# A change to a kernel

A Trainium2 kernel in Tile. Each change is traced through the code before it is run; then its result is given, and at the end why.

## The inputs

From the reference program:

~~~python
kernel_name = 'mk_decoder_postln_d2_seqx_r4_4b9cbd'
~~~

The reference program's inputs, by name, type and shape:

~~~text
x: float32 [8, 256, 256]
ctx_768: float32 [8, 77, 192]
L0_attn_Wq: float32 [256, 256]
L0_attn_Wk: float32 [256, 256]
L0_attn_Wv: float32 [256, 512]
L0_attn_Wg: float32 [256, 512]
L0_attn_gk_w1: float32 [256, 16]
L0_attn_gk_w2: float32 [16, 256]
L0_attn_gk_b2: float32 [256]
L0_attn_g_norm_w: float32 [128]
L0_attn_Wo: float32 [512, 256]
L0_xattn_Wq: float32 [256, 256]
L0_xattn_bq: float32 [256]
L0_xattn_Wkv: float32 [512, 192]
L0_xattn_bkv: float32 [512]
L0_xattn_Wo: float32 [256, 256]
L0_xattn_bo: float32 [256]
L0_ffn_Wg: float32 [256, 8]
L0_ffn_W1: float32 [8, 256, 512]
L0_ffn_W2: float32 [8, 256, 512]
L0_ffn_W3: float32 [8, 512, 256]
L1_attn_Wq: float32 [256, 256]
L1_attn_bq: float32 [256]
L1_attn_Wk: float32 [256, 256]
L1_attn_bk: float32 [256]
L1_attn_Wv: float32 [256, 256]
L1_attn_bv: float32 [256]
L1_attn_Wo: float32 [256, 256]
L1_attn_bo: float32 [256]
L1_xattn_Wq: float32 [256, 256]
L1_xattn_bq: float32 [256]
L1_xattn_Wk: float32 [192, 256]
L1_xattn_bk: float32 [256]
L1_xattn_Wv: float32 [192, 256]
L1_xattn_bv: float32 [256]
L1_xattn_Wo: float32 [256, 256]
L1_xattn_bo: float32 [256]
L1_ffn_gate_w: float32 [8, 256]
L1_ffn_w1: float32 [8, 256, 256]
L1_ffn_b1: float32 [8, 256]
L1_ffn_w2: float32 [8, 256, 256]
L1_ffn_b2: float32 [8, 256]
~~~

## The kernel

This version passes the check below. Parts that the changes do not touch are left out, as marked.

~~~python
from contextlib import ExitStack
import numpy as np
import concourse.bass as bass
import concourse.tile as tile
from concourse import mybir
from concourse._compat import with_exitstack
from concourse.masks import make_identity
F32 = mybir.dt.float32
BF16 = mybir.dt.bfloat16
I32 = mybir.dt.int32
AF = mybir.ActivationFunctionType
ALU = mybir.AluOpType
AX = mybir.AxisListType
PSUM = bass.MemoryType.PSUM
P = 128
B, S, D = 8, 256, 256
NT = B * S
NC = NT // P
NG = NT // 512
KV, DC = 77, 192
H, DH = 16, 16
GH, DV = 4, 128
NE = 8
FF = 512
CAP = int(1.25 * NT / NE)
NB0 = 2 * NT // P + NE - 1
NBS = 2 * NT // P + NE // 2
NS = -(-CAP // P)
NB1 = NE * NS
EPS = 1e-5
BIG = 1e30
# ... lines 32 to 36 left out
def decoder_kernel(ctx: ExitStack, tc: tile.TileContext, a, out):
    nc = tc.nc
    cpool = ctx.enter_context(tc.tile_pool(name="const", bufs=1))
    small = ctx.enter_context(tc.tile_pool(name="small", bufs=4))
    ps = ctx.enter_context(tc.tile_pool(name="ps", bufs=8, space=PSUM))
    dram = ctx.enter_context(tc.tile_pool(name="dram", bufs=1, space=bass.MemoryType.DRAM))
    def mm(dst, pairs):
        n = len(pairs)
        for i, (l, r) in enumerate(pairs):
            nc.tensor.matmul(dst, l, r, start=(i == 0), stop=(i == n - 1))
    def load(pool, name, src, shape, pattern=None, eng=None, **kw):
# ... lines 48 to 50 left out
    def load_k(pool, name, src, n, eng=None):
        return load(pool, name, src, [P, src.shape[0] // P, n], "(c p) n -> p c n", p=P, eng=eng)
    def load_192(pool, name, src, n, eng=None):
# ... lines 54 to 57 left out
    def load_row(pool, name, src):
# ... lines 59 to 62 left out
    def load_col(pool, name, src, eng=None):
# ... lines 64 to 68 left out
    ones = cpool.tile([P, P], F32, tag="ones", name="ones")
# ... lines 70 to 82 left out
    def moments(b, y):
        st = small.tile([P, 2, 6], F32, tag="st2", name="st2")
        mv = small.tile([P, 2, 2], F32, tag="mv2", name="mv2")
        rs = small.tile([P, 2], F32, tag="rs2", name="rs2")
        nm = small.tile([P, 2], F32, tag="nm2", name="nm2")
        for c in range(2):
            nc.vector.bn_stats(st[:, c, :], y[:, c, :])
        for c in range(2):
            nc.vector.bn_aggr(mv[:, c, :], st[:, c, :])
        nc.gpsimd.tensor_scalar(rs, mv[:, :, 1], EPS, None, ALU.add)
        nc.gpsimd.tensor_tensor(rs, rs, mhalf[:, 0:2], ALU.pow)
        nc.gpsimd.tensor_scalar(nm, mv[:, :, 0], -1.0, None, ALU.mult)
        nc.gpsimd.tensor_tensor(nm, nm, rs, ALU.mult)
        waiting[b] = y, rs, nm
    def norm(b):
        y, rs, nm = waiting.pop(b)
        for c in range(2):
            nc.scalar.activation(
                x[:, 2 * b + c, :], y[:, c, :], AF.Identity, bias=nm[:, c:c + 1], scale=rs[:, c:c + 1]
            )
# ... lines 103 to 106 left out
    def keep_rate(n):
        p = ps.tile([P, 512], F32, tag="ps", name="p_none")
        for i in range(n):
            nc.tensor.matmul(p[:, 0:P], ident, ident, start=True, stop=True)
    def turn_batch(b):
        pt = ps.tile([P, 2, 2, P], F32, tag="ps", name="pt_x")
# ... lines 113 to 124 left out
        with tc.manual_schedule(engines=ORDERED):
# ... lines 126 to 131 left out
    def gla(late_loads):
        back = ExitStack()
        bw = back.enter_context(tc.tile_pool(name="gla_bw", bufs=1, side="right", reuse_waits="tile"))
        bk = back.enter_context(tc.tile_pool(name="gla_bk", bufs=2, side="right", reuse_waits="tile"))
        front = ExitStack()
        wp = front.enter_context(tc.tile_pool(name="gla_w", bufs=1, reuse_waits="tile"))
        gp = front.enter_context(tc.tile_pool(name="gla_g", bufs=2, reuse_waits="tile"))
        wk = front.enter_context(tc.tile_pool(name="gla_wk", bufs=2, reuse_waits="tile"))
        w1 = wp.tile([P, 2, 32], F32, tag="w1", name="w1")
        w2 = wp.tile([64, 256], F32, tag="w2", name="w2")
        one = wp.tile([64, 1], F32, tag="one", name="one")
# ... lines 143 to 164 left out
        def kept(pool, shape, tag, value, n=2):
            r = []
            for i in range(n):
                t = pool.tile(shape, F32, tag=f"{tag}{i}", name=f"{tag}{i}")
                (nc.gpsimd if len(made) % 2 else nc.vector).memset(t, value)
                made.append(t)
                r.append(t)
            return r
# ... lines 173 to 176 left out
        qT, kT, v, gate, bT, po_, on, near_ = {}, {}, {}, {}, {}, {}, {}, {}
        def turn_in(b):
            pt = ps.tile([P, 2, 2, P], F32, tag="ps", name="pt_in")
# ... lines 180 to 186 left out
                p = ps.tile([P, 2, S], F32, tag="ps", name="p_" + name)
# ... lines 188 to 196 left out
            p = ps.tile([P, 2, S], F32, tag="ps", name="p_r")
# ... lines 198 to 203 left out
            z = ps.tile([P, 2, S], F32, tag="ps", name="p_z")
# ... lines 205 to 212 left out
        def two(b, l):
# ... lines 214 to 217 left out
        def decay(b):
            e, _ = ez.pop(b)
# ... lines 220 to 253 left out
            p = ps.tile([P, 512], F32, tag="ps", name="p_v")
# ... lines 255 to 266 left out
            p = ps.tile([P, 512], F32, tag="ps", name="p_g")
            mm(p, [(xt(dc, 2 * b + c), wg[:, dc, :]) for dc in range(2)])
            nc.scalar.activation(gate[b][:, c, :], p, AF.Silu)
        def near(b, c):
            p = near_[b, c] = [ps.tile([P, 2, NEAR, 32], F32, tag="ps", name="p_near") for _ in range(2)]
# ... lines 272 to 301 left out
        def far(b, c):
            p = [ps.tile([P, 2, 2, P], F32, tag="ps", name="p_far") for _ in range(2)]
# ... lines 304 to 327 left out
            po = ps.tile([P, GH, DV], F32, tag="ps", name="p_o")
# ... lines 329 to 343 left out
            on[b, c] = bk.tile([P, GH, DV], F32, tag="on", name="on")
# ... lines 345 to 349 left out
        def turn(b, c):
            o = on.pop((b, c))
            pt = ps.tile([P, GH, P], F32, tag="ps", name="pt_o")
# ... lines 353 to 357 left out
            py = ps.tile([P, 2, D], F32, tag="ps", name="p_y")
# ... lines 359 to 394 left out
        def first():
            p = ps.tile([P, 512], F32, tag="ps", name="p_first")
            for i in range(4):
                nc.tensor.transpose(p[:, i * P:(i + 1) * P], ident, ident)
            t = small.tile([P, 1], F32, tag="first", name="first")
# ... lines 400 to 417 left out
    class Steps:
        def __init__(self, w, mxs, wk, bk, clamp=None):
# ... lines 420 to 429 left out
            p = ps.tile([P, S], F32, tag="ps", name="p_q")
# ... lines 431 to 442 left out
            p = ps.tile([P, 2, P], BF16, tag="ps", name="p_mx")
# ... lines 444 to 455 left out
        def keep(self, b, h, pv):
# ... lines 457 to 466 left out
                pt = ps.tile([P, H, 32], F32, tag="ps", name="pt_u")
# ... lines 468 to 485 left out
        def turn(self, b):
            o = self.o[b]
            pt = ps.tile([P, 2, 2, P], F32, tag="ps", name="pt_o")
# ... lines 489 to 497 left out
            py = self.py[b] = ps.tile([P, 2, D], F32, tag="ps", name="p_y")
# ... lines 499 to 502 left out
    def xcontext(w, ctxT, es):
        wkk, bk, wv, bv = w[2:6]
# ... lines 505 to 509 left out
            p = ps.tile([P, 4, KV], F32, tag="ps", name="p_k")
# ... lines 511 to 523 left out
            p = ps.tile([P, D], F32, tag="ps", name="p_v")
# ... lines 525 to 537 left out
    def xattn(w, given, clamp, route, es):
        context, keys, vals = given
        wk = es.enter_context(tc.tile_pool(name="x_wk", bufs=2, reuse_waits="tile"))
        st = Steps(w, max_buffers(wk), wk, wk, clamp)
        def maxima(b, c):
            tiles = [ps.tile([P, 4, KV], F32, tag="ps", name="p_s") for _ in range(4)]
# ... lines 544 to 553 left out
        def weigh(b, t):
            tiles = [ps.tile([P, 2, S], F32, tag="ps", name="p_st") for _ in range(4)]
            for i in range(2):
                for j in range(4):
                    r = slice(32 * j, 32 * j + 32)
                    nc.tensor.matmul(
                        tiles[j][0:KV, i, :], keys[r, t, b, i, :], st.qT[b][r, t, :],
                        start=(i == 0), stop=False, skip_group_check=True,
                    )
            st.shift(b, tiles, t, KV)
            e = weights[b, t] = wk.tile([P, 4, 2, S], F32, tag="e", name="e", bufs=2)
            for i, p in enumerate(tiles):
                nc.scalar.activation(
                    e[0:KV, i].rearrange("p i q -> p (i q)"), p[0:KV].rearrange("p i q -> p (i q)"), AF.Exp
                )
# ... lines 569 to 572 left out
            pv = ps.tile([P, 2, S], F32, tag="ps", name="p_pv")
# ... lines 574 to 580 left out
        if clamp is None:
            return [
# ... lines 583 to 601 left out
                *route(0, 1),
                (st.divide, 0),
                *route(1, 1),
                *route(2, 1),
            ], [
                (st.turn, -1),
                (st.project, -1),
                (st.settle, -1),
                *route(1, 1)[0:1],
                *route(2, 1)[0:1],
                (norm, -1),
                (turn_batch, -1),
                *route(0, 1)[0:1],
# ... lines 615 to 629 stand in the diff
            (clip, 0, 0),
            (maxima, 1, 0),
            (average, 0, 0),
            (clip, 0, 1),
            (maxima, 1, 1),
            (average, 0, 1),
# ... lines 636 to 676 stand in the diff
        tk = es.enter_context(tc.tile_pool(name="s_tk", bufs=2, side="right", reuse_waits="tile"))
        kvp = fs.enter_context(tc.tile_pool(name="s_kv", bufs=1, side="right", reuse_waits="tile"))
        wk = fs.enter_context(tc.tile_pool(name="s_wk", bufs=2, side="right", reuse_waits="tile"))
        st = Steps(w, max_buffers(kvp), wk, tk)
        vals = []
        for i in range(2):
            v = kvp.tile([P, 2, H, 32], F32, tag=f"vals{i}", name=f"vals{i}")
            nc.gpsimd.memset(v[:, :, :, DH:32], 1.0)
            vals.append(v)
        kTs, weights = {}, {}
        def keys(b, h):
            if h == 0:
                kTs[b] = wk.tile([P, 2, 2, S], F32, tag="kT", name="kT")
            p = ps.tile([P, S], F32, tag="ps", name="p_k")
# ... lines 691 to 697 left out
            p = ps.tile([P, 2, D], F32, tag="ps", name="p_v")
# ... lines 699 to 707 left out
            tiles = [ps.tile([P, 2, S], F32, tag="ps", name=name) for _ in range(4)]
# ... lines 709 to 728 left out
        def weigh(b, t, c):
            tiles = [ps.tile([P, 2, S], F32, tag="ps", name="p_st") for _ in range(4)]
            o = slice((1 - c) * P, (2 - c) * P)
            for i in range(2):
                for j in range(4):
                    r = slice(32 * j, 32 * j + 32)
                    nc.tensor.matmul(
                        tiles[j][:, i, :], kTs[b][r, t, i, c * P:(c + 1) * P], st.qT[b][r, t, :],
                        start=(i == 0), stop=False, skip_group_check=True,
                    )
            st.shift(b, tiles, t, P)
            for i, p in enumerate(tiles):
                e = wk.tile([P, 2, S], F32, tag="e", name="e", bufs=18)
                nc.scalar.activation(
                    e.rearrange("p i q -> p (i q)"), p.rearrange("p i q -> p (i q)"), AF.Exp
                )
                nc.gpsimd.affine_select(
                    out=e[:, :, o], in_=e[:, :, o], compare_op=ALU.is_ge, fill=0.0, base=0,
                    pattern=[[0, 2], [2 * c - 1, P]], channel_multiplier=1 - 2 * c,
                )
                weights[b, t, i, c] = e
# ... lines 750 to 753 left out
            pv = ps.tile([P, 2, S], F32, tag="ps", name="p_pv")
# ... lines 755 to 761 left out
        return [
# ... lines 763 to 779 left out
            (norm, -1),
            (values, 1),
            (maxima, 1, 0, 1),
            (norm, 2),
# ... lines 784 to 789 left out
            (st.divide, 0),
            (add, 3),
        ]
# ... lines 793 to 799 stand in the diff
            self.acc = self.kept([NC + 1, NE], "acc", BF16)
            nc.vector.memset(self.acc[:, 0, :], 0.0)
            self.p = {}
            self.row = self.kept([2, NC], "row", BF16)
            self.blk = self.kept([2, NC], "blk")
            if layer:
                self.table = self.kept([NB1], "table")
# ... lines 807 to 812 stand in the diff
            return self.pool.tile([P, *shape], dtype, tag=tag, name=tag)
        def temp(self, shape, tag, dtype=F32, **kw):
            return self.work.tile([P, *shape], dtype, tag=tag, name=tag, **kw)
        def chunks(self, b):
            if b < B - 2:
# ... lines 818 to 824 stand in the diff
        def logits(self, b):
            cs = self.chunks(b)
            if cs is None:
                return
            n = cs.stop - cs.start
            p = ps.tile([P, 512], F32, tag="ps", name="p_l")
            for c in range(n):
                mm(p[:, c * NE:(c + 1) * NE], [(xt(dc, cs.start + c), self.wg[:, dc, :]) for dc in range(2)])
            pl = p[:, 0:n * NE].rearrange("p (c e) -> p c e", e=NE)
            lg = self.lg[:, cs, :]
            if self.layer:
                sm = self.temp([4], "sm")[:, 0:n]
                nc.vector.tensor_reduce(sm, pl, AX.X, ALU.max)
# ... lines 838 to 841 left out
        def rank(self, b):
            cs = self.chunks(b)
            if cs is None:
                return
            n = cs.stop - cs.start
            lg = self.lg[:, cs, :]
            if self.layer:
                sm = self.temp([4], "sum")[:, 0:n]
                nc.vector.tensor_reduce(sm, lg, AX.X, ALU.add)
                nc.vector.reciprocal(sm, sm)
                nc.vector.tensor_tensor(lg, lg, sm.unsqueeze(2).broadcast_to([P, n, NE]), ALU.mult)
# ... lines 853 to 870 stand in the diff
            if cs is None:
                return
            n = cs.stop - cs.start
            p = self.p[b] = ps.tile([P, 512], F32, tag="ps", name="p_rank")
            pairs = [
                (upper, self.sel[:, cs, :].rearrange("p c e -> p (c e)")),
                (onesb, self.acc[:, cs, :].rearrange("p c e -> p (c e)")),
            ]
            if self.layer:
                pairs.append((onesb[0:1, :], capb[0:1, 0:n * NE]))
            mm(p[:, 0:n * NE], pairs)
        def place(self, b):
            cs = self.chunks(b)
            if cs is None:
                return
            n = cs.stop - cs.start
            p = self.p.pop(b)
            pos = p[:, 0:n * NE].rearrange("p (c e) -> p c e", e=NE)
            if self.layer:
                far = self.temp([4, NE], "far")[:, 0:n]
                last = caps[:, 1, 0:NE].unsqueeze(1).broadcast_to([P, n, NE])
                nc.vector.tensor_tensor(far, pos, last, ALU.is_ge)
                nc.vector.scalar_tensor_tensor(far, far, 8192.0, pos, ALU.mult, ALU.add)
                pos = far
            t = self.temp([2, n, NE], f"t{n}")
            q = self.temp([2, n], f"q{n}")
            for k in range(2):
                nc.vector.tensor_tensor(t[:, k], self.m[:, k, cs, :], pos, ALU.mult)
            nc.vector.tensor_reduce(q, t, AX.X, ALU.add)
            row, blk = self.row[:, :, cs], self.blk[:, :, cs]
            bi = self.temp([2, n], f"bi{n}", I32)
            nc.vector.tensor_scalar(blk, q, 1.0 / P, 1.0 / 256 - 0.5, ALU.mult, ALU.add)
            nc.vector.tensor_copy(bi, blk)
# ... lines 904 to 917 stand in the diff
                )
            else:
                oh = self.oh[:, :, cs, :]
            shape = [P, 2, n, P]
            nc.vector.tensor_tensor(
                oh, iotab.unsqueeze(1).unsqueeze(1).broadcast_to(shape), row.unsqueeze(3).broadcast_to(shape),
                ALU.is_equal,
            )
        def enter(self, b):
            cs = self.chunks(b)
            if cs is None or not self.layer:
                return
            oh, ob = self.oh.pop(b), self.ob.pop(b)
            p = ps.tile([P, 512], F32, tag="ps", name="p_tok")
            mm(p[:, 0:2 * NB1], [
                (oh[:, k, c, :], ob[:, k, c].rearrange("p i n -> p (i n)"))
                for k in range(2) for c in range(cs.stop - cs.start)
            ])
            nc.vector.scalar_tensor_tensor(
                self.table, p[:, NB1:2 * NB1], float(P), self.table, ALU.mult, ALU.add
            )
            nc.vector.tensor_tensor(self.table, self.table, p[:, 0:NB1], ALU.add)
        def choose(self):
# ... lines 941 to 976 stand in the diff
            y, rs, nm = waiting.pop(b)
            o = self.temp([2, D], "plain", bufs=2)
            for c in range(2):
                nc.scalar.activation(o[:, c, :], y[:, c, :], AF.Identity, bias=nm[:, c:c + 1], scale=rs[:, c:c + 1])
            self.given.append(nc.sync.dma_start(
                out=out[S * b:S * (b + 1), :].rearrange("(c p) d -> p c d", p=P), in_=o
            ))
    def routing(route):
        def steps(i, late):
            return [
# ... lines 987 to 994 stand in the diff
        return iota[:, 1:1 + 2 * NC].rearrange("p (c k) -> p k c", k=2)[:, :, cs]
    def gather(out, table, index):
        nc.gpsimd.indirect_dma_start(
            out=out, out_offset=None, in_=table,
            in_offset=bass.IndirectOffsetOnAxis(ap=index, axis=0),
        )
    def scatter(table, index, rows, sent):
        s = nc.gpsimd.indirect_dma_start(
            out=table, out_offset=bass.IndirectOffsetOnAxis(ap=index, axis=0), in_=rows, in_offset=None,
        )
        for other in sent:
            tc.declare_no_dep(s.ins, other.ins, reason="no two slots go to one place")
        sent.append(s)
    def load_back(z, rows, sent):
        s = nc.sync.dma_start(out=z, in_=rows)
        for other in sent:
            tc.add_manual_dep(
                s.ins, other.ins.name,
                mybir.DependencyInfo(mybir.DependencyClass.Sync, mybir.DependencyReason.DATA),
                reason="any block may have written these rows",
# ... lines 1015 to 1034 left out
    def ffn0(r, w1, w2, w3, ys, dump, meanwhile):
        rows = r.rows.rearrange("c k p d -> (c k p) d")
        with ExitStack() as es:
            es.enter_context(tc.manual_schedule(engines=ORDERED - {mybir.EngineType.Pool}))
            gp = es.enter_context(tc.tile_pool(name="f_g", bufs=1, reuse_waits="tile"))
            wk = es.enter_context(tc.tile_pool(name="f_wk", bufs=3, reuse_waits="tile"))
            p = ps.tile([P, 512], F32, tag="ps", name="p_cnt")
            mm(p[:, 0:NE], [(onesb, r.acc[:, NC, :])])
            over = gp.tile([P, NE, NC], F32, tag="over", name="over")
# ... lines 1044 to 1049 left out
            before = gp.tile([P, NE, NE], F32, tag="before", name="before")
# ... lines 1051 to 1061 left out
            pt = ps.tile([P, 512], F32, tag="ps", name="p_tok")
            for k in range(2):
                ob = gp.tile([P, NC, NB0], BF16, tag="ob", name="ob")
                o2 = gp.tile([P, NC, 2, NB0], BF16, tag=f"o2{k}", name="o2")
# ... lines 1066 to 1080 left out
            tok = gp.tile([P, NB0], I32, tag="tok", name="tok")
            dst = gp.tile([P, NB0], I32, tag="dst", name="dst")
            none = gp.tile([P, NB0], F32, tag="none", name="none")
# ... lines 1084 to 1089 left out
            bi = gp.tile([P, NB0], I32, tag="bei", name="bei")
# ... lines 1091 to 1114 left out
                pt = ps.tile([P, 512], F32, tag="ps", name="pt_g")
# ... lines 1116 to 1122 left out
                u = ps.tile([P, FF], F32, tag="ps", name="p_u")
                v = ps.tile([P, FF], F32, tag="ps", name="p_v")
# ... lines 1125 to 1136 left out
                pt = ps.tile([P, 512], F32, tag="ps", name="pt_h")
# ... lines 1138 to 1142 left out
            def output(i):
                hT, e = hTs.pop(i)
                y = ps.tile([P, D], F32, tag="ps", name="p_y")
                for f in range(4):
                    nc.tensor.matmul(
                        y, hT[:, f * P:(f + 1) * P], w3[:, bass.ds(e * (4 * D) + f * D, D)],
# ... lines 1149 to 1151 left out
                nc.vector.tensor_copy(yo, y)
                scatter(ys, dst[:, i:i + 1], yo, sent)
            def blocks(first, end):
                for i in range(first - 4, end + 1):
# ... lines 1156 to 1163 stand in the diff
            blocks(0, NBS)
            n = nc.values_load(used[0:1, 0:1], min_val=1, max_val=NB0)
            with tc.If(n > NBS):
                blocks(NBS, NB0)
            return wgt, sent
    def ffn1(r, b1, b2, b1r, w1, w2, ys, dump):
        rows = r.rows.rearrange("c k p d -> (c k p) d")
        with ExitStack() as es:
# ... lines 1172 to 1195 stand in the diff
                for k, b in ((0, b1r), (1, b2.rearrange("p e d -> p (e d)"))):
                    nc.tensor.matmul(
                        p[:, k, :], ones[0:1, :], b[0:1, bass.ds(e * D, D)],
                        start=(k == 0), stop=False, skip_group_check=True,
                    )
                sums.append(p)
            def into(k, i, lT, w):
                for f in range(2):
                    nc.tensor.matmul(
                        sums[i][:, k, :], lT[:, f, :], w[:, bass.ds(e * (2 * D) + f * D, D)],
                        start=False, stop=(f == 1), skip_group_check=True,
                    )
            def turned(t, name):
                pt = ps.tile([P, 512], F32, tag="ps", name="pt_" + name)
                for f in range(2):
                    nc.tensor.transpose(pt[:, f * P:(f + 1) * P], t[:, f * P:(f + 1) * P], ident)
                tT = wk.tile([P, 2, P], F32, tag=name + "T", name=name + "T")
                (nc.scalar.copy if name == "h" else nc.vector.tensor_copy)(
                    tT, pt[:, 0:2 * P].rearrange("p (k t) -> p k t", k=2)
# ... lines 1215 to 1248 stand in the diff
                st = small.tile([P, 6], F32, tag="st1", name="st1")
                mv = small.tile([P, 2], F32, tag="mv1", name="mv1")
                rs = small.tile([P, 1], F32, tag="rs1", name="rs1")
                nc.vector.scalar_tensor_tensor(y, sums[i][:, 1, :], wts[i][:, 0:1], own[i], ALU.mult, ALU.add)
# ... lines 1253 to 1255 left out
                nc.gpsimd.tensor_tensor(rs, rs, mhalf[:, 0:1], ALU.pow)
                ends.append((y, mv, rs))
            fixed = []
            for i, (y, mv, rs) in enumerate(ends):
                nc.vector.tensor_scalar(y, y, mv[:, 0:1], rs, ALU.subtract, ALU.mult)
                s = nc.gpsimd.indirect_dma_start(
# ... lines 1262 to 1271 stand in the diff
                s.ins, other.ins.name,
# ... lines 1273 to 1286 stand in the diff
            nc.vector.tensor_tensor(r.lg, r.lg, r.keep.unsqueeze(1).broadcast_to([P, NC, NE]), ALU.mult)
            t = gp.tile([P, 2, NC, NE], F32, tag="t", name="t")
            for k in range(2):
                nc.vector.tensor_tensor(t[:, k], r.m[:, k], r.lg, ALU.mult)
            nc.vector.tensor_reduce(wgt, t, AX.X, ALU.add)
            sent = []
            for e in range(NE):
                xg = wk.tile([P, 2, NS * P], F32, tag="xgT", name="xgT")
                for i in range(NS):
                    g = wk.tile([P, D], F32, tag="xg", name="xg", bufs=6)
                    gather(g, rows, src[:, NS * e + i:NS * e + i + 1])
                    pt = ps.tile([P, 512], F32, tag="ps", name="pt_g")
# ... lines 1299 to 1305 left out
                    u = ps.tile([P, NS * P], F32, tag="ps", name="p_u")
                    mm(u, [(w1[:, e, dc, f * P:(f + 1) * P], xg[:, dc, :]) for dc in range(2)])
                    nc.scalar.activation(hT[:, f, :], u, AF.Silu, bias=b1[:, e, f:f + 1])
                for i in range(NS):
                    y = ps.tile([P, D], F32, tag="ps", name="p_y")
                    yo = wk.tile([P, D], F32, tag="yo", name="yo", bufs=6)
                    mm(y, [(hT[:, f, i * P:(i + 1) * P], w2[:, e, f, :]) for f in range(2)])
                    nc.vector.tensor_tensor(yo, y, b2[:, e, :], ALU.add)
                    scatter(ys, dst[:, NS * e + i:NS * e + i + 1], yo, sent)
            for b in range(B):
                z = wk.tile([P, 4, D], F32, tag="z", name="z")
                load_back(z, returned(ys, 2)[b], sent)
                y = wk.tile([P, 2, D], F32, tag="yc", name="yc")
                for c in range(2):
                    m = 2 * b + c
                    for k in range(2):
                        nc.vector.scalar_tensor_tensor(
# ... lines 1323 to 1333 stand in the diff
        return (
            load_k(pool, n + "wq", a[n + "_Wq"], D, eng), bq,
            lk(pool, n + "wk", a[n + "_Wk"], D, eng), load_col(pool, n + "bk", a[n + "_bk"], eng),
            lk(pool, n + "wv", a[n + "_Wv"], D, eng), load_row(pool, n + "bv", a[n + "_bv"]),
            load_k(pool, n + "wo", a[n + "_Wo"], D, eng), load_row(pool, n + "bo", a[n + "_bo"]),
        )
# ... lines 1340 to 1347 left out
    ys = dram.tile([2 * NT + P * NB0, D], F32, tag="ys", name="ys")
    right, early = ExitStack(), ExitStack()
    with tc.tile_pool(name="x0_w", bufs=1) as xw:
# ... lines 1351 to 1364 left out
        ctxT, tri, wg0, wg1, b1, iota, tid, dump, caps, half = (
# ... lines 1366 to 1370 left out
        identb, onesb, upper, iotab = (
# ... lines 1372 to 1374 left out
        for t, src in (
            (identb, ident), (onesb, ones), (upper, lent["upper"]), (iotab, iota), (capb[:, 0:2 * NE], caps[:, 0, :]),
            (capb[:, 2 * NE:4 * NE], caps[:, 0, :]),
        ):
# ... lines 1379 to 1394 left out
            run(round_of(last_steps, B) + round_of(last_steps, B + 1))
    late = ctx.enter_context(tc.tile_pool(name="late_w", bufs=1, reuse_waits="tile"))
    with tc.tile_pool(name="ffn0_w", bufs=1, side="right", reuse_waits="tile") as fw:
# ... lines 1398 to 1413 stand in the diff
        fs = ExitStack()
        steps = self_attn(w_s1, masks, *combine(ys, sent, wgt, ck), w_x1[7], right, fs)
        xs = ExitStack()
        context, *given = xcontext(w_x1, ctxT, xs)
# ... lines 1418 to 1425 left out
        steps, last_steps = xattn((*w_x1[:7], None), (None, *given), 10000.0, routing(lambda: r1), xs)
# ... lines 1427 to 1431 left out
        fw = right.enter_context(tc.tile_pool(name="ffn1_w", bufs=1, side="right", reuse_waits="tile"))
# ... lines 1433 to 1438 left out
        b2 = fw.tile([P, NE, D], F32, tag="b2", name="b2")
# ... lines 1440 to 1448 left out
def _constants():
# ... lines 1450 to 1452 left out
    near = [s == r]
    for w in WIDTHS[:NEAR - 1]:
        near.append((s // (2 * w) == r // (2 * w)) & (s % (2 * w) < w) & (r % (2 * w) >= w))
    far = np.stack([np.where(f, np.float32(-BIG), np.float32(0)) for f in (t > u, t < u)], 1)
# ... lines 1457 to 1471 left out
def _laid_out(inputs):
# ... lines 1473 to 1482 left out
    order = np.arange(H).reshape(2, 2, 4).transpose(0, 2, 1).reshape(H)
    for n in ("L0_xattn", "L1_xattn", "L1_attn"):
# ... lines 1485 to 1487 left out
        bk = a[n + "_bk"].reshape(H, DH)
# ... lines 1489 to 1494 left out
def kernel(**inputs):
# ... lines 1496 to 1498 left out
    arrays, args = {}, {}
    for name, v in _laid_out(inputs).items():
        arrays[f"in_{name}"] = v
        args[name] = nc.dram_tensor(f"in_{name}", v.shape, mybir.dt.from_np(v.dtype), kind="ExternalInput").ap()
    out = nc.dram_tensor("out_0", (NT, D), F32, kind="ExternalOutput").ap()
# ... lines 1504 to 1507 left out
~~~

## The check

Each version is built for the chip and then run in the instruction-level simulator with its race detector on. The run must end, and the outputs must be finite and agree with the reference within bounds. A version can fail by a data race, a semaphore race, a deadlock, NaN or inf, wrong values, a read of memory that it has not written, or a refusal by the build. The simulator fills memory that was never written with NaN and refuses most reads of bytes that still belong to an earlier tile. Tile gives a tile its slot at its first write; tiles of one tag take their slots in the order in which the code first writes them, while other ready work may be reordered; a deadlock over slots is found when the kernel is built.

## Change 1, to the kernel above

~~~diff
--- before.py
+++ after.py
@@ -615,15 +615,13 @@
                 *route(1, 1)[1:2],
                 *route(2, 1)[1:2],
             ]
-        (store, _), (enter, _) = route(0, 2)
-        (count, _), (logits, _) = route(1, 2)
-        (place, _), (rank, _) = route(2, 2)
-        plain, give, choose, rate = route(3, 0)
+        (store, _), (logits, _), (rank, _) = route(0, 2)[0], route(1, 2)[1], route(2, 2)[1]
+        plain, give = route(3, 0)
         return [
             (st.less_max, 0),
             (st.queries, 1, 1),
+            (st.turn, -1),
             (norm, -2),
-            (st.turn, -1),
             (weigh, 0, 0),
             (st.project, -1),
             (weigh, 0, 1),
@@ -636,41 +634,31 @@
             (st.parts, 1),
             (st.settle, -1),
             (turn_batch, -2),
-            *route(0, 2),
+            (store, -2),
+            (give, -4),
             (st.residual, 0),
             (st.queries, 2, 0),
             (st.divide, 0),
-            *route(1, 2),
-            *route(2, 2),
+            (logits, -2),
+            (rank, -2),
+            (plain, -3),
         ], [
             (st.turn, B - 1),
             (st.project, B - 1),
             (st.settle, B - 1),
-            (count, B - 3),
             (norm, B - 2),
             (turn_batch, B - 2),
             (store, B - 2),
-            (plain, 0),
-            (plain, 1),
             (logits, B - 2),
-            (rank, B - 2),
             (norm, B - 1),
             (turn_batch, B - 1),
             (store, B - 1),
-            (place, B - 3),
+            (give, B - 4),
+            (rank, B - 2),
+            (plain, B - 3),
             (logits, B - 1),
-            (give, 0),
-            (give, 1),
-            (count, B - 2),
+            (give, B - 3),
             (rank, B - 1),
-            (count, B - 1),
-            (place, B - 2),
-            (place, B - 1),
-            (choose, 0),
-            (enter, B - 3),
-            (enter, B - 2),
-            (enter, B - 1),
-            (rate, 0),
         ]
     def self_attn(w, masks, bring, add, bias, es, fs):
         wkk, bk, wv, bv = w[2:6]
@@ -793,7 +781,7 @@
     class Route:
         def __init__(self, layer, wg, pool, work):
             self.layer, self.wg, self.pool, self.work = layer, wg, pool, work
-            self.rows = dram.tile([NC, 2, P, D], F32, tag="rows", name="rows")
+            self.rows = dram.tile([NC, 1 if layer else 2, P, D], F32, tag="rows", name="rows")
             self.lg = self.kept([NC, NE], "lg")
             self.m = self.kept([2, NC, NE], "m")
             self.sel = self.kept([NC, NE], "sel", BF16)
@@ -807,6 +795,7 @@
                 nc.vector.memset(self.table, 0.0)
                 self.oh, self.ob = {}, {}
                 self.given = []
+                self.rk = self.kept([NC, NE], "rk")
             else:
                 self.oh = self.kept([2, NC, P], "oh", BF16)
         def kept(self, shape, tag, dtype=F32):
@@ -818,7 +807,7 @@
                 return slice(2 * b - 2, 2 * b + 2) if b % 2 else None
             return slice(2 * b, 2 * b + 2)
         def store(self, b):
-            for k in range(2):
+            for k in range(1 if self.layer else 2):
                 nc.sync.dma_start(
                     out=self.rows[2 * b:2 * b + 2, k].rearrange("c p d -> p c d"), in_=x[:, 2 * b:2 * b + 2, :]
                 )
@@ -853,18 +842,18 @@
             shape = [P, n, NE, NE]
             mine = lg.unsqueeze(3).broadcast_to(shape)
             other = lg.unsqueeze(2).broadcast_to(shape)
-            gt = self.temp([4, NE, NE], "gt")[:, 0:n]
-            eq = self.temp([4, NE, NE], "eq")[:, 0:n]
+            gt = self.temp([4, NE, NE], "gt", bufs=1)[:, 0:n]
+            eq = self.temp([4, NE, NE], "eq", bufs=1)[:, 0:n]
             nc.vector.tensor_tensor(gt, other, mine, ALU.is_gt)
             nc.vector.tensor_tensor(eq, other, mine, ALU.is_equal)
             nc.vector.tensor_tensor(eq, eq, tri.unsqueeze(1).broadcast_to(shape), ALU.mult)
             nc.vector.tensor_tensor(gt, gt, eq, ALU.add)
-            rk = self.temp([4, NE], "rk")[:, 0:n]
+            rk = self.rk[:, cs, :] if self.layer else self.temp([4, NE], "rk")[:, 0:n]
             nc.vector.tensor_reduce(rk, gt, AX.X, ALU.add)
             nc.vector.tensor_scalar(self.sel[:, cs, :], rk, 1.0, None, ALU.is_le)
             for c in range(cs.start, cs.stop):
                 nc.vector.tensor_tensor(self.acc[:, c + 1, :], self.acc[:, c, :], self.sel[:, c, :], ALU.add)
-            for k in range(2):
+            for k in range(0 if self.layer else 2):
                 nc.vector.tensor_scalar(self.m[:, k, cs, :], rk, float(k), None, ALU.is_equal)
         def count(self, b):
             cs = self.chunks(b)
@@ -904,14 +893,14 @@
             nc.vector.tensor_copy(blk, bi)
             nc.vector.scalar_tensor_tensor(row, blk, -float(P), q, ALU.mult, ALU.add)
             if self.layer:
-                oh = self.oh[b] = self.temp([2, n, P], f"oh{n}", BF16)
+                oh = self.oh[b] = self.temp([2, n, P], f"oh{n}", BF16, bufs=1)
                 shape = [P, 2, n, NB1]
-                ob = self.temp([2, n, NB1], f"ob{n}", BF16)
+                ob = self.temp([2, n, NB1], f"ob{n}", BF16, bufs=1)
                 nc.vector.tensor_tensor(
                     ob, iota[:, 0:NB1].unsqueeze(1).unsqueeze(1).broadcast_to(shape),
                     blk.unsqueeze(3).broadcast_to(shape), ALU.is_equal,
                 )
-                o2 = self.ob[b] = self.temp([2, n, 2, NB1], f"o2{n}", BF16)
+                o2 = self.ob[b] = self.temp([2, n, 2, NB1], f"o2{n}", BF16, bufs=1)
                 nc.vector.tensor_scalar(o2[:, :, :, 0, :], ob, tid[:, 0:1], None, ALU.mult)
                 nc.vector.tensor_tensor(
                     o2[:, :, :, 1, :], ob, turns(cs).unsqueeze(3).broadcast_to(shape), ALU.mult
@@ -941,36 +930,80 @@
             p = ps.tile([P, 512], F32, tag="ps", name="p_cnt")
             mm(p[:, 0:NE], [(onesb, self.acc[:, NC, :])])
             keep = self.keep = self.kept([NE], "keep")
-            nc.vector.tensor_scalar(keep, p[:, 0:NE], float(CAP), None, ALU.is_le)
             first = self.first = self.kept([NE], "first")
             prior = self.temp([NE, NE], "prior")
+            n = self.temp([2], "n")
+            self.n = self.kept([2], "ni", I32)
+            nc.vector.tensor_scalar(keep, p[:, 0:NE], float(CAP), None, ALU.is_le)
             nc.vector.tensor_tensor(prior, tri, keep.unsqueeze(1).broadcast_to([P, NE, NE]), ALU.mult)
             nc.vector.tensor_reduce(first, prior, AX.X, ALU.add)
             nc.vector.scalar_tensor_tensor(first, first, 0.0, keep, ALU.is_equal, ALU.mult)
+            nc.vector.tensor_tensor(prior[:, 0, :], first, iota[:, 0:NE], ALU.mult)
+            nc.vector.tensor_scalar(prior[:, 1, :], keep, 1.0 / NE, None, ALU.add)
+            nc.vector.tensor_reduce(n, prior[:, 0:2, :], AX.X, ALU.add)
+            nc.vector.tensor_copy(self.n, n)
+        def slots(self):
+            own = self.temp([2, NC, NE], "own", bufs=1)
+            sa = self.temp([2, NC], "sa", BF16)
+            f = self.first.unsqueeze(1).broadcast_to([P, NC, NE])
+            nc.vector.tensor_tensor(own[:, 0], self.sel, f, ALU.mult)
+            nc.vector.tensor_tensor(own[:, 1], self.acc[:, 0:NC, :], f, ALU.mult)
+            with nc.allow_low_precision("whole numbers up to 16"):
+                nc.vector.tensor_reduce(sa, own, AX.X, ALU.add)
+            p = ps.tile([P, 512], F32, tag="ps", name="p_rank")
+            mm(p[:, 0:NC], [(upper, sa[:, 0]), (onesb, sa[:, 1])])
+            q = self.temp([NC], "q")
+            blk = self.temp([NC], "blk")
+            bi = self.temp([NC], "bi", I32)
+            row = self.temp([NC], "row", BF16)
+            nc.vector.scalar_tensor_tensor(q, sa[:, 0], -64.0 * P, p[:, 0:NC], ALU.mult, ALU.add)
+            nc.vector.tensor_scalar(blk, q, 1.0 / P, 64 + 1.0 / 256 - 0.5, ALU.mult, ALU.add)
+            nc.vector.tensor_copy(bi, blk)
+            nc.vector.tensor_copy(blk, bi)
+            nc.vector.scalar_tensor_tensor(q, blk, -float(P), q, ALU.mult, ALU.add)
+            nc.vector.tensor_scalar(row, q, 64.0 * P, None, ALU.add)
+            ob = self.temp([NC, NS], "ob", BF16)
+            o2 = self.temp([NC, 2, NS], "o2", BF16)
+            shape = [P, NC, NS]
+            nc.vector.tensor_tensor(
+                ob, iota[:, 0:NS].unsqueeze(1).broadcast_to(shape), blk.unsqueeze(2).broadcast_to(shape), ALU.is_equal
+            )
+            nc.vector.tensor_scalar(o2[:, :, 0, :], ob, tid[:, 0:1], None, ALU.mult)
+            nc.vector.tensor_tensor(
+                o2[:, :, 1, :], ob, iota[:, 1:1 + NC].unsqueeze(2).broadcast_to(shape), ALU.mult
+            )
+            p = ps.tile([P, 512], F32, tag="ps", name="p_tok")
+            for h in range(2):
+                oh = self.temp([NC // 2, P], "oh", BF16)
+                shape = [P, NC // 2, P]
+                nc.vector.tensor_tensor(
+                    oh, iotab.unsqueeze(1).broadcast_to(shape),
+                    row[:, h * (NC // 2):(h + 1) * (NC // 2)].unsqueeze(2).broadcast_to(shape), ALU.is_equal,
+                )
+                for c in range(NC // 2):
+                    nc.tensor.matmul(
+                        p[:, 0:2 * NS], oh[:, c, :], o2[:, h * (NC // 2) + c].rearrange("p i n -> p (i n)"),
+                        start=(h + c == 0), stop=(h == 1 and c == NC // 2 - 1),
+                    )
+            at = self.temp([NS], "at")
+            tok = self.kept([NS], "tok", I32)
+            nc.vector.tensor_scalar(at, p[:, NS:2 * NS], float(P), -float(P), ALU.mult, ALU.add)
+            nc.vector.tensor_tensor(at, at, p[:, 0:NS], ALU.add)
+            nc.vector.tensor_scalar(tok, at, 0.0, None, ALU.max)
+            return tok
         def weigh(self):
-            keep, first = self.keep, self.first
             w = self.temp([NC, NE], "w")
             nc.vector.tensor_tensor(w, self.lg, self.sel, ALU.mult)
-            nc.vector.tensor_tensor(w, w, keep.unsqueeze(1).broadcast_to([P, NC, NE]), ALU.mult)
+            nc.vector.tensor_tensor(w, w, self.first.unsqueeze(1).broadcast_to([P, NC, NE]), ALU.mult)
             ws = self.temp([NC], "ws")
             nc.vector.tensor_reduce(ws, w, AX.X, ALU.add)
             pt = ps.tile([P, 512], F32, tag="ps", name="pt_w")
             nc.tensor.transpose(pt[0:NC, 0:P], ws, ident)
             wT = self.temp([P], "wT")
             nc.scalar.copy(wT[0:NC, :], pt[0:NC, 0:P])
-            self.wrows = dram.tile([2 * NT, 1], F32, tag="wrows", name="wrows")
-            for k in range(2):
-                nc.sync.dma_start(
-                    out=self.wrows.rearrange("(c k p) o -> c k (p o)", k=2, p=P)[:, k, :], in_=wT[0:NC, :]
-                )
-            n = self.temp([2], "n")
-            at = self.temp([NE], "at")
-            self.n = self.kept([2], "ni", I32)
-            nc.vector.tensor_tensor(at, first, iota[:, 0:NE], ALU.mult)
-            nc.vector.tensor_reduce(n[:, 0:1], at, AX.X, ALU.add)
-            nc.vector.tensor_reduce(n[:, 1:2], keep, AX.X, ALU.add)
-            nc.vector.tensor_scalar(n[:, 1:2], n[:, 1:2], 1.0, None, ALU.add)
-            nc.vector.tensor_copy(self.n, n)
+            wrows = dram.tile([NT, 1], F32, tag="wrows", name="wrows")
+            nc.sync.dma_start(out=wrows.rearrange("(c p) o -> c (p o)", p=P), in_=wT[0:NC, :])
+            return wrows
         def plain(self, b):
             moments(b, x[:, 2 * b:2 * b + 2, :])
         def give(self, b):
@@ -987,8 +1020,7 @@
                 [(lambda b: route().store(b), -late), (lambda b: route().enter(b), -late - 2)],
                 [(lambda b: route().count(b), -late - 1), (lambda b: route().logits(b), -late)],
                 [(lambda b: route().place(b), -late - 1), (lambda b: route().rank(b), -late)],
-                [lambda b: route().plain(b), lambda b: route().give(b), lambda b: route().choose(),
-                 lambda b: route().weigh()],
+                [lambda b: route().plain(b), lambda b: route().give(b)],
             ][i]
         return steps
     def turns(cs):
@@ -1156,8 +1188,8 @@
                     if i == 0:
                         keep_rate(3)
                         returns()
-                    if i == 4:
-                        meanwhile()
+                    if i >= 4 and meanwhile:
+                        meanwhile.pop(0)()
                     for f, n in ((fetch, i + 4), (hidden, i), (output, i - 1), (turn_hidden, i), (turn_rows, i + 2)):
                         if first <= n < end:
                             f(n)
@@ -1172,24 +1204,22 @@
             es.enter_context(tc.manual_schedule(engines=ORDERED - {mybir.EngineType.Pool}))
             gp = es.enter_context(tc.tile_pool(name="m_g", bufs=1, reuse_waits="tile"))
             wk = es.enter_context(tc.tile_pool(name="m_wk", bufs=3, reuse_waits="tile"))
-            pick = gp.tile([P, NS, NE], F32, tag="pick", name="pick")
-            tab = gp.tile([P, NS], F32, tag="tab", name="tab")
-            near = gp.tile([P, NS], I32, tag="near", name="near")
-            nc.vector.tensor_tensor(
-                pick, r.table.rearrange("p (e i) -> p i e", i=NS), r.first.unsqueeze(1).broadcast_to([P, NS, NE]),
-                ALU.mult,
-            )
-            nc.vector.tensor_reduce(tab, pick, AX.X, ALU.add)
-            nc.vector.tensor_scalar(near, tab, -float(P), 0.0, ALU.add, ALU.max)
+            r.choose()
+            unused = gp.tile([P, 1], F32, tag="unused", name="unused")
+            nc.scalar.activation(unused, ones[:, 0:1], AF.Silu)
+            n = nc.values_load(r.n[0:1, 1:2], min_val=1, max_val=NE)
+            with tc.If(n > 2):
+                all_experts(r, b1, b2, w1, w2, ys, dump, rows)
+            tok = r.slots()
             own, wts = [], []
             for i in range(NS):
                 own.append(wk.tile([P, D], F32, tag="own", name="own"))
-                gather(own[i], rows, near[:, i:i + 1])
+                gather(own[i], rows, tok[:, i:i + 1])
+            wrows = r.weigh()
             for i in range(NS):
                 wts.append(wk.tile([P, 1], F32, tag="wts", name="wts"))
-                gather(wts[i], r.wrows, near[:, i:i + 1])
+                gather(wts[i], wrows, tok[:, i:i + 1])
             e = nc.tensor.value_load(r.n[0:1, 0:1], min_val=0, max_val=NE - 1)
-            keep_rate(12)
             sums = []
             for i in range(NS):
                 p = ps.tile([P, 2, D], F32, tag="ps", name="p_u")
@@ -1215,34 +1245,19 @@
                 )
                 return tT
             f1, f2 = (w.rearrange("p e c n -> p (e c n)") for w in (w1, w2))
-            for b in range(2, 5):
+            for b in range(B - 2, B):
                 r.plain(b)
-                r.give(b)
             xgT = [turned(own[i], "xg") for i in range(NS)]
             hs = []
             for i in range(NS):
                 into(0, i, xgT[i], f1)
                 hs.append(wk.tile([P, D], F32, tag="h", name="h"))
                 nc.scalar.activation(hs[i], sums[i][:, 0, :], AF.Silu)
+            for b in range(B - 2, B):
+                r.give(b)
             hT = [turned(hs[i], "h") for i in range(NS)]
-            for b in range(5, B):
-                r.plain(b)
-                r.give(b)
             for i in range(NS):
                 into(1, i, hT[i], f2)
-            at = gp.tile([P, NS], F32, tag="at", name="at")
-            ch = gp.tile([P, NS], F32, tag="ch", name="ch")
-            ci = gp.tile([P, NS], I32, tag="ci", name="ci")
-            second = gp.tile([P, NS], F32, tag="second", name="second")
-            tok = gp.tile([P, NS], I32, tag="tok", name="tok")
-            nc.vector.tensor_scalar(at, tab, -float(P), 0.0, ALU.add, ALU.max)
-            nc.vector.tensor_scalar(ch, at, 1.0 / (2 * P), 1.0 / (4 * P) - 0.5, ALU.mult, ALU.add)
-            nc.vector.tensor_copy(ci, ch)
-            nc.vector.tensor_copy(ch, ci)
-            nc.vector.scalar_tensor_tensor(at, ch, -2.0 * P, at, ALU.mult, ALU.add)
-            nc.vector.tensor_scalar(second, at, float(P), -float(P), ALU.is_ge, ALU.mult)
-            nc.vector.tensor_tensor(at, at, second, ALU.add)
-            nc.vector.scalar_tensor_tensor(tok, ch, float(P), at, ALU.mult, ALU.add)
             ends = []
             for i in range(NS):
                 y = wk.tile([P, D], F32, tag="y1", name="y1")
@@ -1262,10 +1277,9 @@
                     out=out, out_offset=bass.IndirectOffsetOnAxis(ap=tok[:, i:i + 1], axis=0), in_=y, in_offset=None,
                 )
                 after(s, r.given)
+                for other in fixed:
+                    tc.declare_no_dep(s.ins, other.ins, reason="slots of one token have the same row")
                 fixed.append(s)
-            n = nc.values_load(r.n[0:1, 1:2], min_val=1, max_val=NE)
-            with tc.If(n > 2):
-                all_experts(r, b1, b2, w1, w2, ys, dump, rows, fixed)
     def after(s, others):
         for other in others:
             tc.add_manual_dep(
@@ -1273,14 +1287,29 @@
                 mybir.DependencyInfo(mybir.DependencyClass.Sync, mybir.DependencyReason.DATA),
                 reason="it writes the same rows",
             )
-    def all_experts(r, b1, b2, w1, w2, ys, dump, rows, fixed):
+    def all_experts(r, b1, b2, w1, w2, ys, dump, rows):
         with ExitStack() as es:
             gp = es.enter_context(tc.tile_pool(name="a_g", bufs=1, reuse_waits="tile"))
             wk = es.enter_context(tc.tile_pool(name="a_wk", bufs=3, reuse_waits="tile"))
+            for k in range(2):
+                nc.vector.tensor_scalar(r.m[:, k], r.rk, float(k), None, ALU.is_equal)
+            for b in range(B):
+                r.count(b)
+                r.place(b)
+                r.enter(b)
             src = gp.tile([P, NB1], I32, tag="src", name="src")
             dst = gp.tile([P, NB1], I32, tag="dst", name="dst")
             none = gp.tile([P, NB1], F32, tag="none", name="none")
-            nc.vector.tensor_scalar(src, r.table, -float(P), 0.0, ALU.add, ALU.max)
+            at = gp.tile([P, NB1], F32, tag="at", name="at")
+            ch = gp.tile([P, NB1], F32, tag="ch", name="ch")
+            nc.vector.tensor_scalar(at, r.table, -float(P), 0.0, ALU.add, ALU.max)
+            nc.vector.tensor_scalar(ch, at, 1.0 / (2 * P), 1.0 / (4 * P) - 0.5, ALU.mult, ALU.add)
+            nc.vector.tensor_copy(src, ch)
+            nc.vector.tensor_copy(ch, src)
+            nc.vector.scalar_tensor_tensor(at, ch, -2.0 * P, at, ALU.mult, ALU.add)
+            nc.vector.tensor_scalar(none, at, float(P), -float(P), ALU.is_ge, ALU.mult)
+            nc.vector.tensor_tensor(at, at, none, ALU.add)
+            nc.vector.scalar_tensor_tensor(src, ch, float(P), at, ALU.mult, ALU.add)
             nc.vector.scalar_tensor_tensor(none, r.table, 0.0, dump[:, 0:NB1], ALU.is_equal, ALU.mult)
             nc.vector.scalar_tensor_tensor(dst, r.table, -float(P), none, ALU.add, ALU.add)
             wgt = gp.tile([P, 2, NC], F32, tag="wgt", name="wgt")
@@ -1323,11 +1352,15 @@
                             y[:, c, :], z[:, 2 * c + k, :], wgt[:, k, m:m + 1], y[:, c, :] if k else x[:, m, :],
                             ALU.mult, ALU.add,
                         )
-                moments(b, y)
-                norm(b)
-                after(nc.sync.dma_start(
-                    out=out[S * b:S * (b + 1), :].rearrange("(c p) d -> p c d", p=P), in_=x[:, 2 * b:2 * b + 2, :]
-                ), fixed)
+                if b == 0:
+                    nc.sync.dma_start(out=r.rows[0:2, 0].rearrange("c p d -> p c d"), in_=y)
+                nc.gpsimd.tensor_copy(x[:, 2 * b:2 * b + 2, :], y)
+            nc.vector.memset(r.first, 0.0)
+            for b in range(B - 2):
+                r.plain(b)
+                earlier = r.given[b:b + 1]
+                r.give(b)
+                after(r.given[-1], earlier)
     def attn_weights(pool, n, wide, eng=None):
         lk = load_192 if wide else load_k
         bq = load_col(pool, n + "bq", a[n + "_bq"], eng)
@@ -1398,16 +1431,24 @@
         fw3 = fw.tile([P, NE * 4 * D], F32, tag="fw3", name="fw3")
         load_experts(fw3, D, "L0_ffn_W3", 4)
         masks = late.tile([P, 2, P], BF16, tag="masks", name="masks")
-        w_late = []
-        def meanwhile():
-            w_late.append(attn_weights(late, "L1_attn", False, nc.scalar))
-            w_late.append(attn_weights(late, "L1_xattn", True, nc.scalar))
+        w_s1, w_x1 = [], []
+        def late_load(w, f, n, k, *args):
+            return lambda: w.append(f(late, n + k.lower(), a[n + "_" + k], *args))
+        meanwhile = []
+        for w, n, lk in ((w_s1, "L1_attn", load_k), (w_x1, "L1_xattn", load_192)):
+            meanwhile += [
+                late_load(w, load_k, n, "Wq", D, nc.scalar), late_load(w, load_col, n, "bq", nc.scalar),
+                late_load(w, lk, n, "Wk", D, nc.scalar), late_load(w, load_col, n, "bk", nc.scalar),
+                late_load(w, lk, n, "Wv", D, nc.scalar), late_load(w, load_row, n, "bv"),
+                late_load(w, load_k, n, "Wo", D, nc.scalar), late_load(w, load_row, n, "bo"),
+            ]
+        def last_loads():
             far = load(late, "far", a["c_far"], [P, 2, P], "p (k s) -> p k s", nc.scalar, k=2)
-            for w in w_late:
+            nc.vector.tensor_copy(masks, far)
+            for w in (w_s1, w_x1):
                 quarter(w)
-            nc.vector.tensor_copy(masks, far)
+        meanwhile.append(last_loads)
         wgt, sent = ffn0(r0, fw1, fw2, fw3, ys, dump, meanwhile)
-        w_s1, w_x1 = w_late
     early.close()
     with ExitStack() as es:
         ck = right.enter_context(tc.tile_pool(name="c_wk", bufs=2, side="right", reuse_waits="tile"))
~~~

### Trace

1. Hunks in order.
- `xattn` steps: `enter`, `count`, `place`, `choose` and `rate` leave the rounds; `plain` runs at -3, `give` at -4; `st.turn` precedes `norm`.
- `Route`: layer-1 `rows` is [16,1,P,D] under DRAM tag `rows`; new kept `rk`; `store` writes k=0 only; `gt`, `eq`, `oh{n}`, `ob{n}`, `o2{n}` take bufs=1; `m` is not written by `rank` for layer 1.
- `choose` also makes `self.n`; new `slots` returns `tok`; `weigh` masks by `first` and returns `wrows` [NT,1].
- `meanwhile` becomes a list of closures.
- `ffn1`: `choose`, the `If` with `all_experts`, then `slots`, gathers and scatters. The scatters get `declare_no_dep`.
- `all_experts` builds `m`, `count`, `place`, `enter`, recomputes `src`, writes `x`, `rows` and `first`.

2. Do the unpackings fit? `route(0, 2)[0]` is `(store, -2)`, `route(1, 2)[1]` is `(logits, -2)`, `route(2, 2)[1]` is `(rank, -2)`. `route(3, 0)` is now a list of two, so `plain, give = route(3, 0)` fits.

3. Is every batch normalised once by `plain` and given once? With B=8, rounds 0..7 run `plain` for 0..4 and `give` for 0..3. The last list adds `give` 4, `plain` 5, `give` 5. `ffn1` runs both for 6 and 7. At round 3, `plain(0)` follows `norm(0)` from round 2, so `x` is final. `waiting[b]` is shared by both uses, but `norm` pops its entry before `plain` sets it. Live `rs2`/`nm2` pairs at the tail are batches 4, 6 and 7, three of the `bufs=4`; `norm(6)` and `norm(7)` release two before `plain(5)`. No slot cycle appears.

4. Rank order. `chunks` gives slices 0:4, 4:8, 8:12 at b=1,3,5, then 12:14 and 14:16. Round 7 does `logits(5)` and `rank(5)`; the last list does 6 and 7 in order, each after its `turn_batch`. The `acc` chain `acc[:, c + 1]` from `acc[:, c]` is therefore whole before `choose` reads `acc[:, NC]`.

5. Who writes `r.m` before a read? The loop `range(0 if self.layer else 2)` drops it, but `all_experts` begins with `r.m[:, k]` from `r.rk`, and `rank` filled `self.rk[:, cs, :]` for all 16 chunks. `place` and the `wgt` product come later.

6. `choose` numbers: `prior[:, 0, :]` is `first` times iota, `prior[:, 1, :]` is `keep + 1/8`. Their sums are the expert index and kept count + 1. Assignments total 4096 and eight capacities give 2560, so all eight cannot be kept and n is at most 8, inside `max_val=NE`.

7. `slots` by hand. CAP=320, NS=3. For a selected token `q = pos - 8192`. At pos 0, blk = round(-0.496) = 0; at 127, round(0.496) = 0; at 128, round(0.504) = 1. Then `row` returns to 0..127. An unselected token gets blk of 64 or more, so `ob` is 0 there. `sa` is at most 16, exact in BF16, and the reduction sits under `allow_low_precision`. Values of `o2` are at most 127 and 16, also exact.

8. The p_tok group starts only at h=0,c=0 and stops at h=1,c=7: 16 matmuls in one bank, 6 columns, one `first_mm`. The PSUM page of the Trainium skill says that first flag clears the bank's bits, so the rest accumulate. The second `oh` has the same tag as the first, whose readers all precede it on TensorE.

9. `tok`: column NS+i holds chunk+1, so `P*(c+1) - P + tid` is the token. An empty slot gives max(-128, 0) = 0, inside the [NT] rows. The `rows` view with k=1 has 2048 rows, all stored by `store(0..7)`.

10. Does an empty slot write the right value? It gathers row 0 and token 0's weight. If token 0 is not with `first`, the weight is 0 and the result is the plain norm of row 0. Otherwise it repeats the real slot's result. So every scatter that writes row 0 holds the same value.

11. DRAM tag `rows` with `bufs=1` now has two shapes. Layer 0 finishes its gathers first. This closes.

12. `all_experts` indices: table value minus P is `P*(2c+k)+tid`. `ch` is the floor by 256, the remainder loses 128 when at least 128, and `src = 128*ch + at`. For c=15,k=1,tid=127: 4095, ch 15, remainder 255 to 127, src 2047. In range.

13. One-buffer `oh4`, `ob4`, `o24`: `count`, `place`, `enter` run per b, and `enter` pops before the next `place`. No later write needs a tile whose reader is still ahead in program order.

14. After a taken `If`, `memset(r.first, 0.0)` makes every slot empty and every weight 0. Row 0 is then rewritten from `own`; `r.rows[0:2, 0]` was set to `y` for b=0, so the rewrite is the normed combined value. `x` holds `y` for batches 6 and 7, which the outer `plain` reads. Batches 0..5 are given again, and `earlier = r.given[b:b + 1]` names the first write of the same b, since `given[0..5]` was filled in order. `after(s, r.given)` covers both sets and the last two.

15. `meanwhile`: 17 entries, popped at i=4..36, 33 chances with NBS=36. It is empty before the conditional `blocks(NBS, NB0)`, so no load hides in that `If`. The weights append in the order wq,bq,wk,bk,wv,bv,wo,bo, matching `w[2:6]`. `late_load` takes `w` and `lk` as arguments, so the loop closure is safe. `quarter` runs last.

16. The three scatters to `out`: can two touch one row unordered? Block 2 always has empty slots (at most 320 of 384), hence row 0. Block 1 does if the count is below 256, block 0 if the count is below 128, if token 0 belongs to `first` or if none is kept. `tc.declare_no_dep(s.ins, other.ins` drops Tile's dependency between them, and the DMA page of the Trainium skill says two DMAs through one engine are not ordered. The bytes agree, so the values hold. Whether the detector resolves indirect rows or honours the declaration is not shown. The earlier code also sent empty slots to row 0; whether its raw `out` was tracked is not shown either. This remains open as a possible DRAM race.

17. Space: `rk` adds 512 bytes, `slots` a few KiB of temporaries; halved `gt`, `eq`, `oh4` give room back. The totals are in left-out lines.

18. Weighing: no wrong value, unwritten read or slot cycle was found. The one real fault candidate is the overlapping row-0 scatters, met last and with identical bytes. The riskiest new access otherwise is the re-give in `all_experts`, closed by `after(r.given[-1], earlier)`. The forecast is a pass, with a data race as the chief alternative.

Verdict before the run: it passes the check (chance of passing: 66 in 100).

### Result

The version failed with a data race.

~~~text
RaceCondition: Single-core race (core 0)
WRITE(out_0) without proper synchronization with prior op WRITE(out_0) that updates DMASW1_49 to 288, but this WRITE only waited on DMASW1_49 >= 176. Both are SDMA packets (numbered per (queue, engine) ring, over the whole run, in the order their producers registered them): prior is packets on SWDGE queue 0 (qPoolDynamic) engines 8,9,10,11,12,13,14,15 (#89 on engine 0); current is packets on SWDGE queue 0 (qPoolDynamic) engines 0,1,2,3,4,5,6,7,8,9,10,11,12,13,14,15 (#90 on engine 0): the two DMAs spray these bytes over their engines differently (or the simulator does not know which engine move [cut]
Prior Instruction I-13066 :  PL DMACopy wait:S[DVE_49]>=1682 out=[dt.float32@out_0_set:[[256, 2048], [1, 256]]] in=[dt.float32@y1_13041_set:[[256, 128], [1, 256]], dt.int32@tok_12895_set+1:[[3, 128], [1, 1]], R[Pool_last_index_13064]] queue=qPoolDynamic mode=Copy oob_is_err=True cce_op=AluOpType.bypass single_packet=False ant_dge_precooked=False  update:S[DMASW1_49]+=16
Current Instruction I-13070 :  PL DMACopy wait:S[DVE_49]>=1683 out=[dt.float32@out_0_set:[[256, 2048], [1, 256]]] in=[dt.float32@y1_13050_set:[[256, 128], [1, 256]], dt.int32@tok_12895_set+2:[[3, 128], [1, 1]], R[Pool_last_index_13068]] queue=qPoolDynamic mode=Copy oob_is_err=True cce_op=AluOpType.bypass single_packet=False ant_dge_precooked=False  update:S[DMASW2_49]+=16
~~~

## Trying a fix

Step 16 found this: I-13066 is the scatter through `tok` column 1, I-13070 through column 2. The second waits for DMASW1_49 >= 176, not the first's 288. The message is cut after its engine lists. Each scatter must wait for all in `fixed`, replacing the false `declare_no_dep`.

~~~diff
--- before.py
+++ after.py
@@ -1277,7 +1277,5 @@
                     out=out, out_offset=bass.IndirectOffsetOnAxis(ap=tok[:, i:i + 1], axis=0), in_=y, in_offset=None,
                 )
-                after(s, r.given)
-                for other in fixed:
-                    tc.declare_no_dep(s.ins, other.ins, reason="slots of one token have the same row")
+                after(s, r.given + fixed)
                 fixed.append(s)
     def after(s, others):
~~~

Each scatter to `out` now depends through a semaphore on every earlier scatter as well as on the plain stores, so the wait must cover 288 before I-13070 writes. The edges run only backwards in program order, so no cycle arises, and no tile or byte of space is added. The remaining risk is another race that this one hid, most likely around the stores and gathers after the `If`, where dependencies reach instructions inside it. Chance of passing: 85 in 100.

The patched version passed the check.

The run confirms that the named order ends the report; the patched version was not run on a chip. The patch cures the fault: the writers of the shared row now wait for each other. It gives up the overlap of the three scatters that the declaration had allowed. It does not show whether deleting the declaration alone would have sufficed. No other printed place shows the same slip.

## Why change 1 failed

The rule that decides is that unordered writes of shared bytes are a race whatever their values. The DMA page of the Trainium skill makes the completion semaphore the only order between DMAs. Before the change no declaration stood here, so Tile probably ordered the scatters itself.

Two plain writes of equal bytes would probably leave the right row on a chip; that is an inference and was not run.

The trace in hindsight. Step 16 reached the place, then said "The bytes agree, so the values hold" and left the race open; step 18 forecast a pass. Equal values were allowed to outweigh a missing order, although the check lists data races apart from wrong values. The diff itself showed the change: the declaration is new, and its reason, "slots of one token have the same row", admits the shared row. The earlier code sent its empty slots to row 0 too, with no declaration and no manual order among its scatters, and it passed; that suggests Tile ordered those writes, a clue that step 16 left as "not shown".

Step 15 says 33 chances with the list popped at i=4..36; 17 entries are gone by i=20, so its conclusion stands.

To carry over. When a change adds `declare_no_dep` between two writes, work out every row that each can name, padding slots included. If they share a row and no other wait orders them, it is a race for this checker even if the bytes written are equal.
